# A change to a kernel

A Trainium2 kernel in raw Bass. Each change is traced through the code before it is run; then its result is given, and at the end why.

## The inputs

From the reference program:

~~~python
kernel_name = 'mk_vit_tower_cls_d1_tok_img768_r4_4bf7af'
~~~

The reference program's inputs, by name, type and shape:

~~~text
x: float32 [4, 3, 64, 64]
cls_tok: float32 [1, 1, 192]
L0_tok_W0: float32 [64, 48]
L0_tok_b0: float32 [64]
L0_tok_W1: float32 [64, 192]
L0_tok_b1: float32 [64]
L0_tok_W2: float32 [64, 768]
L0_tok_b2: float32 [64]
L0_tok_Wf: float32 [192, 192]
L0_tok_bf: float32 [192]
L0_tok_idx0: int32 [4096]
L0_tok_idx1: int32 [1024]
L0_tok_idx2: int32 [256]
L0_attn_w_qkv: float32 [192, 576]
L0_attn_w_proj: float32 [192, 192]
L0_attn_b_proj: float32 [192]
L0_ffn_router_w: float32 [192, 8]
L0_ffn_router_b: float32 [8]
L0_ffn_w1: float32 [8, 192, 512]
L0_ffn_w2: float32 [8, 192, 512]
L0_ffn_w3: float32 [8, 512, 192]
~~~

## The kernel

This version passes the check below. Parts that the changes do not touch are left out, as marked.

~~~python
from contextlib import ExitStack
import concourse.bass as bass
from concourse import mybir
ALU = mybir.AluOpType
ACT = mybir.ActivationFunctionType
AX_X = mybir.AxisListType.X
F32 = mybir.dt.float32
BF16 = mybir.dt.bfloat16
I32 = mybir.dt.int32
U32 = mybir.dt.uint32
B = 4
GRID = 64
CH = 3
GP = 16
N = GRID * GRID // GP
S = N + 1
C = 192
KH = C // 2
EMB = 64
H = 8
D = C // H
HG = 4
G = H // HG
HP = 32
GH = HG * D
P = 128
HALVES = N // P
TILES = B * HALVES + 1
CLS = TILES - 1
E = 8
HID = 512
HC = HID // P
ROW = C + 4
REG = (B * S + P - 1) // P * P
SLOTS = (B * S + E * (P - 1)) // P
STEPS = 4
assert (SLOTS - 3) % STEPS == 0
PAD_ROW = E * REG
NO_ROW = 1 << 20
EPS = 1e-5
SCALE = float(D) ** -0.5
G1 = 2
G2 = 8
N1, N2 = N // 4, N // 16
V0, V1, V2 = CH, CH * 4, CH * 16
L0, L1, L2 = GP * V0, GP * V1, GP * V2
GATHERS = GP // G2 + GP // G1 + HALVES * GP
COL1 = GP // G2
COL0 = COL1 + GP // G1
K_ID = 0
K_I1 = K_ID + P
K_MQ = K_I1 + 2 * HALVES * P
K_M8 = K_MQ + HG
K_SEL = K_M8 + G * H
K_E = K_SEL + G * P
K_BASE = K_E + E
K_TRI = K_BASE + E
K_ONE = K_TRI + P
K_J = K_ONE + P
NJ = REG // P
K_LE = K_J + E * NJ
K_S = K_LE + E * E
K_S128 = K_S + SLOTS * E
K_END = K_S128 + SLOTS
def build(nc, pix0, pix1, pix2, idx, lw, wft, lb, bf, cls_tok, wqkv, wproj, bproj, rw, rb, w1, w2, w3,
          consts, interp2, out):
    with ExitStack() as ctx:
        def sb(name, shape, dt=F32):
            return ctx.enter_context(nc.sbuf_tensor(name, shape, dt))
        area = sb("area", [P, 2 * H * HALVES * S])
        def carve(at, *shape):
            n = 1
            for size in shape[1:]:
                n *= size
            names = " ".join("abcd"[:len(shape) - 1])
            sizes = dict(zip("abcd", shape[1:]))
            return area[0:shape[0], at:at + n].rearrange(f"p ({names}) -> p {names}", **sizes), at + n
        def sem(name):
            return ctx.enter_context(nc.semaphore(name))
        scratch = nc.dram_tensor("routed_rows", (PAD_ROW + P, ROW), F32, kind="Internal").ap()
        psum = ctx.enter_context(nc.psum_tensor("psum", [P, 8, 512], F32))
        bank = [psum[:, i, :] for i in range(8)]
        k = sb("k", [P, K_END])
        ident = k[:, K_ID:K_ID + P]
        idx_sb = sb("idx_sb", [P, GATHERS], I32)
        lw_sb, at = carve(0, EMB, L0 + L1 + L2)
        wft_sb, at = carve(at, EMB, 3, C)
# ... lines 88 to 143 left out
        h1 = rows[:, :, 0:C]
        rows_i = rows[:, :, :].bitcast(I32)
        stat2 = sb("stat2", [P, 2, 6])
        vare = sb("vare", [P, TILES])
        xn2 = sb("xn2", [P, 2, C])
        xt2 = sb("xt2", [KH, 2, 2, P])
        logits = sb("logits", [P, 2, E])
        top = sb("top", [P, 2, E])
        topi = sb("topi", [P, 2, E], U32)
        ntop = sb("ntop", [P, 2])
        prob_e = sb("prob_e", [P, 2, E])
        prob_s = sb("prob_s", [P, 2])
        chosen = sb("chosen", [P, TILES, E], BF16)
        place = sb("place", [P, 2, E])
        place2 = sb("place2", [P, 2, E])
        pos = sb("pos", [P, TILES])
        pos_i = sb("pos_i", [P, TILES], I32)
        empty = sb("empty", [P, 1, ROW])
        slot_f = sb("slot_f", [1, 2, SLOTS])
        slot_g = sb("slot_g", [1, SLOTS])
        slot_i = sb("slot_i", [1, 2, SLOTS], I32)
        xs, at = carve(0, P, SLOTS * ROW)
        xs_i = xs[:, :].bitcast(I32)
        xn3, at = carve(at, P, C)
        xt3, at = carve(at, KH, 2, P)
        gate, at = carve(at, P, HID)
        hid, at = carve(at, P, HID)
        hid_t, at = carve(at, P, HC, P)
        o_bf = sb("o_bf", [P, C], BF16)
        y, at = carve(at, P, C)
        y_row = sb("y_row", [P, 1], U32)
        nt, at = carve(at, 1, E * NJ + 6 * E)
        upto, at = carve(at, 1, E * E + E)
        le, at = carve(at, 1, SLOTS * E)
        wle, at = carve(at, 1, SLOTS * E)
        idx_in, lw_in, wft_in, k_in, int2_in, small_in, wqkv_in, attn_w_in, rout_w_in = (
            sem(n) for n in ("idx_in", "lw_in", "wft_in", "k_in", "int2_in", "small_in", "wqkv_in", "attn_w_in",
                             "rout_w_in"))
        w_in = [sem(f"w{e}_in") for e in range(E)]
        px2_in, px1_in = sem("px2_in"), sem("px1_in")
        px0_in = [sem(f"px0_in{i}") for i in range(HALVES)]
# ... lines 185 to 205 left out
        lg_mm, lg_ready, ntop_ready, pexp_ready, prob_ready, chosen_ready, rank_mm, place_ready, pos_ready = (
            sem(n) for n in ("lg_mm", "lg_ready", "ntop_ready", "pexp_ready", "prob_ready", "chosen_ready", "rank_mm",
                             "place_ready", "pos_ready"))
        row_ids, empty_ready, empty_out, row_out, cnt_mm, slots_ready = (
            sem(n) for n in ("row_ids", "empty_ready", "empty_out", "row_out", "cnt_mm", "slots_ready"))
        xs_in, xn3_ready, xt3_t, xt3_ev, up_mm, gate_ready, hid_ready, hid_t_t, hid_t_ev, down_mm, obf_ready, y_ready = (
            sem(n) for n in ("xs_in", "xn3_ready", "xt3_t", "xt3_ev", "up_mm", "gate_ready", "hid_ready", "hid_t_t",
                             "hid_t_ev", "down_mm", "obf_ready", "y_ready"))
        y_out, dve_done, h1_ready = (sem(n) for n in ("y_out", "dve_done", "h1_ready"))
        block = ctx.enter_context(nc.Block())
        MISC = (6, 7)
        HEADS = B * H
        PLAN = []
        for b in range(B):
            prev, nxt = b > 0, b + 1 < B
            PLAN += [
                [("ct", b)] + [("rk", b - 2)] * (b > 1),
                [("f", G * b - 1)] * prev + [("q", G * (b + 1))] * nxt,
                [("k", G * (b + 1))] * nxt,
                [("pj", b - 1)] * prev,
                [("q", G * (b + 1) + 1)] * nxt,
                [("f", G * b)] + [("k", G * (b + 1) + 1)] * nxt,
                [("cs", b + 1)] * nxt + [("xr", b - 1)] * prev,
                [("lg", b - 1)] * prev,
            ]
        PLAN += [[("rk", B - 2)], [("f", G * B - 1)], [],
                 [(kind, b) for kind in ("pj", "xr", "lg", "rk") for b in (B - 1, B)] + [("cn", 0)]]
        TURN_LAG = 2
        VALUES_LAG = 6
        FIRST = [(kind, g) for g in range(G) for kind in ("q", "k")] + [("cs", 0)]
        SPARE = {task: bank[MISC[i % 2]] for i, task in enumerate(FIRST + sum(PLAN, []))}
        def after_slots(eng, signal, s, each=1):
            if not (isinstance(s, int) and s == 0):
                eng.wait_ge(signal, s * each)
        @block.sync
        def _(sp):
            sp.dma_start(idx_sb[:, :], idx).then_inc(idx_in, 16)
            sp.dma_start(lw_sb[:, :], lw).then_inc(lw_in, 16)
            sp.dma_start(wft_sb[:, :, :], wft).then_inc(wft_in, 16)
            sp.dma_start(tok_l[L0:P, :, :, :].rearrange("p b h n -> p (b h n)"), interp2).then_inc(int2_in, 16)
            sp.dma_start(wqkv_sb[:, :, :], wqkv.rearrange("(p t) n -> p t n", t=2)).then_inc(wqkv_in, 16)
            sp.dma_start(wproj_sb[:, :, :], wproj).then_inc(attn_w_in, 16)
            sp.dma_start(rw_sb[:, :, :], rw.rearrange("(p t) n -> p t n", t=2)).then_inc(rout_w_in, 16)
            sp.dma_start(rb_sb[:, :], rb.broadcast_to([P, E])).then_inc(rout_w_in, 16)
            sp.wait_ge(empty_ready, 1)
            sp.wait_ge(px0_in[1], 16 * GP)
            for e in range(E):
                sp.dma_start(scratch[e * REG:(e + 1) * REG, :].rearrange("(p t) c -> p t c", p=P),
                             empty[:, :, :].broadcast_to([P, REG // P, ROW])).then_inc(empty_out, 16)
            sp.dma_start(scratch[PAD_ROW:PAD_ROW + P, :], empty[:, 0, :]).then_inc(empty_out, 16)
            for e in range(E):
                for i, w in enumerate((w1, w2)):
                    at = (2 * e + i) * 2 * HID
                    sp.dma_start(w12_sb[:, at:at + 2 * HID],
                                 w[e].rearrange("(p t) n -> p (t n)", t=2)).then_inc(w_in[e], 16)
                sp.dma_start(w3_sb[:, e * HC * C:(e + 1) * HC * C],
                             w3[e].rearrange("(p t) n -> p (t n)", t=HC)).then_inc(w_in[e], 16)
            sp.wait_ge(slots_ready, 1)
            sp.wait_ge(row_out, 16 * TILES)
            def load_slot(s):
                first = sp.value_load(slot_i[0:1, 1, bass.ds(s, 1)], min_val=0, max_val=PAD_ROW)
                after_slots(sp, xs_in, s, 16)
                sp.dma_start(xs[:, bass.ds(s * ROW, ROW)], scratch[bass.ds(first, P), :]).then_inc(xs_in, 16)
            load_slot(0)
            with sp.Fori(1, SLOTS) as s:
                load_slot(s)
        def tiles(b):
            return (HALVES * b, HALVES, P) if b < B else (CLS, 1, B)
        @block.gpsimd
        def _(pool):
            def gather(dst, src, col, signal):
                pool.indirect_dma_start(
                    out=dst, out_offset=None, in_=src,
                    in_offset=bass.IndirectOffsetOnAxis(ap=idx_sb[:, col:col + 1].bitcast(U32), axis=0),
                ).then_inc(signal, 16)
            def inverse_deviation(dst, var, n, signal):
                pool.tensor_tensor(dst, var, half_neg[:, 0:n][0:dst.shape[0]], ALU.pow).then_inc(signal, 1)
            pool.wait_ge(idx_in, 16)
            for g in range(GP // G2):
                gather(px2[:, g, :], pix2, g, px2_in)
            for g in range(GP // G1):
                gather(px1[:, g, :], pix1, COL1 + g, px1_in)
            pool.wait_ge(prep, 2)
            pool.wait_ge(var1_ready, 1)
            inverse_deviation(rstd1[0:B, CLS:TILES], mv1[0:B, CLS, 1:2], 1, rstd1_ready)
            for g in range(GP):
                gather(px0[:, g, :], pix0, COL0 + g, px0_in[0])
            for g in range(GP):
                if g == 13:
                    pool.wait_ge(var1_ready, 2)
                    inverse_deviation(rstd1[:, 0:B], mv1[:, 0:B, 1], B, rstd1_ready)
                gather(px0[:, GP + g, :], pix0, COL0 + GP + g, px0_in[1])
            pool.iota(rows_i[:, 0:CLS, C + 3], [[S, B], [P, HALVES]], base=1,
                      channel_multiplier=1).then_inc(row_ids, 1)
            pool.iota(rows_i[0:B, CLS, C + 3:C + 4], [[0, 1]], base=0, channel_multiplier=S).then_inc(row_ids, 1)
            pool.wait_ge(var1_ready, 3)
            inverse_deviation(rstd1[:, B:2 * B], mv1[:, B:2 * B, 1], B, rstd1_ready)
            def scatter(t, n):
                pool.indirect_dma_start(
                    out=scratch, out_offset=bass.IndirectOffsetOnAxis(ap=pos_i[0:n, t:t + 1].bitcast(U32), axis=0),
                    in_=rows[0:n, t, :], in_offset=None).then_inc(row_out, 16)
            def row_deviations(b):
                pool.wait_ge(var2_ready, b + 1)
                t, n, m = tiles(b)
                inverse_deviation(rows[0:m, t:t + n, C + 1], vare[0:m, t:t + n], n, rstd2_ready)
            def send_rows(b):
                t, n, m = tiles(b)
                pool.wait_ge(pos_ready, b + 1)
                pool.wait_ge(rstd2_ready, b + 1)
                pool.wait_ge(row_ids, 2)
                if b == 0:
                    pool.wait_ge(empty_out, 16 * (E + 1))
                for i in range(n):
                    scatter(t + i, m)
            def spread_queries(n):
                b, g = divmod(n, G)
                pool.wait_ge(q_in, n + 1)
                if b >= 2:
                    pool.wait_ge(sc_mm, H * (b - 1))
                for h in range(HG):
                    pool.tensor_scalar(q_head[:, b % 2, g, h, :], q_sb[:, 0:N], k[0:GH, K_MQ + h:K_MQ + h + 1], None,
                                       ALU.mult).then_inc(q_ev, 1)
            work = {"q": spread_queries, "pj": row_deviations, "rk": send_rows}
            for kind, n in FIRST + sum(PLAN, []):
                if kind in work:
                    work[kind](n)
            for s in range(SLOTS):
                pool.wait_ge(y_ready, s + 1)
                pool.indirect_dma_start(out=out, out_offset=bass.IndirectOffsetOnAxis(ap=y_row[:, 0:1], axis=0),
                                        in_=y[:, :], in_offset=None, bounds_check=B * S - 1,
                                        oob_is_err=False).then_inc(y_out, 16)
            pool.wait_ge(y_out, 16 * SLOTS)
        def probs_in(eng, hh):
            eng.wait_ge(pt_dve, (hh + 2) // 2)
            if hh >= 1:
                eng.wait_ge(pt_act, (hh + 1) // 2)
        @block.tensor
        def _(pe):
            def mm(dst, lhs, rhs, first, last):
                return pe.matmul(dst, lhs, rhs, start=first, stop=last)
            pe.wait_ge(lw_in, 16)
            pe.wait_ge(wft_in, 16)
            rounds = [[(0, L0, 0)], [(L0 + (L1 // G1) * g, L1 // G1, 1) for g in range(G1)]]
            rounds += [[(L0 + L1 + (L2 // G2) * g, L2 // G2, 2) for g in (j, j + 1)] for j in range(0, G2, 2)]
            for r, work in enumerate(rounds):
                if r >= 2:
                    pe.wait_ge(cw_ev, r - 1)
                for i, (at, m, level) in enumerate(work):
                    last = mm(bank[MISC[r % 2]][0:m, i * C:(i + 1) * C], lw_sb[:, at:at + m], wft_sb[:, level, :],
                              True, True)
                last.then_inc(cw_mm, 1)
            pe.wait_ge(k_in, 16)
# ... lines 358 to 433 left out
            def queries_or_keys(kind, n, dst):
                b, g = divmod(n, G)
                at = (0 if kind == "q" else C) + g * GH
                for t in range(2):
                    last = mm(dst[0:GH, 0:S], wqkv_sb[:, t, at:at + GH], xt1[:, t, b, :], t == 0, t == 1)
                last.then_inc(q_mm if kind == "q" else k_mm, 1)
            def class_scores(b, dst):
                pe.wait_ge(qc_ev, G * (b + 1))
                pe.wait_ge(k_ev, G * (b + 1))
                for g in range(G):
                    last = mm(dst[0:H, 0:S], q_cls[:, b % 2, g, :], k_sb[:, b % 2, g, :], g == 0, g == G - 1)
                last.then_inc(csc_mm, 1)
            def class_turn(b, dst):
                pe.wait_ge(crp_ready, b + 1)
                for i in range(HALVES):
                    pe.transpose(dst[:, i * H:(i + 1) * H], probs_c[:, i * P:(i + 1) * P], ident[0:H, 0:H])
                for g in range(G):
                    last = mm(dst[:, 32 + 2 * g:34 + 2 * g], k[0:H, K_SEL + g * P:K_SEL + (g + 1) * P], rp_c[:, :],
                              True, True)
                last.then_inc(cp_t, 1)
            def scores(hh):
                b, h = divmod(hh, H)
                pe.wait_ge(q_ev, hh + 1)
                if h % HG == 0:
                    pe.wait_ge(k_ev, hh // HG + 1)
                if hh >= 2:
                    pe.wait_ge(exp_ready, 2 * (hh - 1))
                for i in range(HALVES):
                    last = mm(bank[2 * (hh % 2) + i][:, 0:S], q_head[:, b % 2, h // HG, h % HG, i * P:(i + 1) * P],
                              k_sb[:, b % 2, h // HG, :], True, True)
                last.then_inc(sc_mm, 1)
            def turn_probs(hh):
                h = hh % H
                pe.wait_ge(exp_ready, 2 * (hh + 1))
                if hh:
                    probs_in(pe, hh - 1)
                for i in range(HALVES):
                    for j in range(HALVES):
                        last = pe.transpose(bank[5][:, (j * HALVES + i) * P:(j * HALVES + i + 1) * P],
                                            probs[:, h, i, j * P:(j + 1) * P], ident)
                last.then_inc(p_t, 1)
# ... lines 475 to 487 left out
            def factors(n, dst):
                pe.wait_ge(rp_rows_ready, n + 1)
                for w in range(2):
                    for i in range(HALVES):
                        at = (w * HALVES + i) * P
                        last = pe.transpose(dst[:, at:at + P], rp_rows[:, w, i, :], ident)
                last.then_inc(rp_t, 1)
            def project(b, dst):
                if b < B:
                    pe.wait_ge(ot_ready, G * (b + 1))
                n = HALVES if b < B else 1
                for i in range(n):
                    for g in range(G):
                        lhs, m = (ot[:, b, g, i * P:(i + 1) * P], P) if b < B else (ot[:, :, g, N], B)
                        last = mm(dst[0:m, i * C:(i + 1) * C], lhs, wproj_sb[:, g, :], g == 0, g == G - 1)
                last.then_inc(proj_mm, 1)
            def turn_rows(b, dst):
                _, n, m = tiles(b)
                pe.wait_ge(xn2_ready, b + 1)
                for i in range(n):
                    for t in range(2):
                        last = pe.transpose(dst[0:KH, (i * 2 + t) * P:(i * 2 + t) * P + m], xn2[0:m, i, t:C:2],
                                            ident[0:m, 0:m])
                last.then_inc(xt2_t, 1)
            def route(b, dst):
                _, n, m = tiles(b)
                pe.wait_ge(xt2_ev, b + 1)
                for i in range(n):
                    for t in range(2):
                        last = mm(dst[0:m, i * E:(i + 1) * E], xt2[:, i, t, 0:m], rw_sb[:, t, :], t == 0, t == 1)
                last.then_inc(lg_mm, 1)
            def rank(b, dst):
                t0, n, m = tiles(b)
                pe.wait_ge(chosen_ready, b + 1)
                for i in range(n):
                    for before in range(t0 + i):
                        mm(dst[0:m, i * E:(i + 1) * E], one_bf[:, 0:m], chosen[:, before, :], before == 0, False)
                    last = mm(dst[0:m, i * E:(i + 1) * E], tri_bf[0:m, 0:m], chosen[0:m, t0 + i, :], t0 + i == 0, True)
                last.then_inc(rank_mm, 1)
            def count(_, dst):
                for t in range(TILES):
                    m = P if t < CLS else B
                    last = mm(dst[0:1, 0:E], one_bf[0:m, 0:1], chosen[0:m, t, :], t == 0, t == TILES - 1)
                last.then_inc(cnt_mm, 1)
            work = {
                "q": (lambda n, dst: queries_or_keys("q", n, dst), q_in), "k": (lambda n, dst: queries_or_keys("k", n, dst), k_ev),
                "cs": (class_scores, cexp_ready), "ct": (class_turn, cp_ev), "f": (factors, rp_ev),
                "pj": (project, h2_ready), "xr": (turn_rows, xt2_ev), "lg": (route, lg_ready), "rk": (rank, place_ready),
                "cn": (count, slots_ready),
            }
            last_turns = []
            def spare(kind, n):
                if len(last_turns) >= 2:
                    before, m = last_turns[-2]
                    pe.wait_ge(work[before][1], m + 1)
                last_turns.append((kind, n))
                work[kind][0](n, SPARE[kind, n])
            pe.wait_ge(rout_w_in, 16 * 2)
            pe.wait_ge(attn_w_in, 16 * 2)
            pe.wait_ge(consts_bf, 2)
            pe.wait_ge(v_ev, 2 * B)
            for task in FIRST:
                spare(*task)
            for hh in range(len(PLAN)):
                if hh < HEADS:
                    scores(hh)
                if TURN_LAG <= hh < HEADS + TURN_LAG:
                    turn_probs(hh - TURN_LAG)
                if hh >= VALUES_LAG and (hh - VALUES_LAG) % HG == 0:
                    values((hh - VALUES_LAG) // HG)
                for task in PLAN[hh]:
                    spare(*task)
            def slot_turn(s):
                pe.wait_ge(xn3_ready, s + 1)
                for t in range(2):
                    last = pe.transpose(bank[2][0:KH, t * P:(t + 1) * P], xn3[:, t:C:2], ident)
                last.then_inc(xt3_t, 1)
            def slot_up(s):
                e = pe.value_load(slot_i[0:1, 0, bass.ds(s, 1)], min_val=0, max_val=E - 1)
                pe.wait_ge(xt3_ev, s + 1)
                for i in range(2):
                    for t in range(2):
                        last = mm(bank[i][:, :], xt3[:, t, :],
                                  w12_sb[:, bass.ds(e * (4 * HID) + (i * 2 + t) * HID, HID)], t == 0, t == 1)
                last.then_inc(up_mm, 1)
            def slot_down(s):
                e = pe.value_load(slot_i[0:1, 0, bass.ds(s, 1)], min_val=0, max_val=E - 1)
                pe.wait_ge(hid_t_ev, s + 1)
                after_slots(pe, obf_ready, s)
                for c in range(HC):
                    last = mm(bank[4][:, 0:C], hid_t[:, c, :], w3_sb[:, bass.ds(e * (HC * C) + c * C, C)],
                              c == 0, c == HC - 1)
                last.then_inc(down_mm, 1)
            def slot_turn_hidden(s):
                pe.wait_ge(hid_ready, s + 1)
                for c in range(HC):
                    last = pe.transpose(bank[3][:, c * P:(c + 1) * P], hid[:, c:HID:HC], ident)
                last.then_inc(hid_t_t, 1)
            pe.wait_ge(slots_ready, 1)
            for e in range(E):
                pe.wait_ge(w_in[e], 16 * 3)
            slot_turn(0)
            slot_up(0)
            slot_turn(1)
            slot_turn_hidden(0)
            def slot_step(s):
                slot_up(s)
                slot_turn(s + 1)
                slot_down(s - 1)
                slot_turn_hidden(s)
            slot_step(1)
            with pe.Fori(0, (SLOTS - 3) // STEPS) as turn:
                for step in range(STEPS):
                    slot_step(turn * STEPS + 2 + step)
            slot_up(SLOTS - 1)
            slot_down(SLOTS - 2)
            slot_turn_hidden(SLOTS - 1)
            slot_down(SLOTS - 1)
        @block.scalar
        def _(act):
            act.dma_start(k[:, :], consts).then_inc(k_in, 16)
            act.dma_start(cls_x[:, :], cls_tok.broadcast_to([B, C])).then_inc(small_in, 16)
            act.dma_start(bf_sb[:, :], bf).then_inc(small_in, 16)
            act.dma_start(lb_sb[:, :], lb).then_inc(small_in, 16)
            act.dma_start(bproj_sb[:, :], bproj.broadcast_to([P, C])).then_inc(attn_w_in, 16)
            def copy(dst, src):
                return act.activation(dst, src, ACT.Copy)
            act.wait_ge(prep, 1)
            act.wait_ge(cw_mm, 1)
            copy(tok_r[0:L0, :], bank[MISC[0]][0:L0, 0:C]).then_inc(cw_ev, 1)
            act.wait_ge(cw_mm, 2)
            copy(c1[:, :, :], bank[MISC[1]][0:L1 // G1, 0:2 * C].rearrange("p (g c) -> p g c", g=2)).then_inc(cw_ev, 1)
            for j in range(G2 // 2):
                act.wait_ge(cw_mm, 3 + j)
                copy(c2[:, 2 * j:2 * j + 2, :],
                     bank[MISC[j % 2]][0:L2 // G2, 0:2 * C].rearrange("p (g c) -> p g c", g=2)).then_inc(cw_ev, 1)
            act.wait_ge(f2_mm, 1)
            copy(tok_r[EMB:P, :], bank[4][EMB:P, 0:C]).then_inc(f2_ev, 1)
# ... lines 626 to 628 left out
            def rows_turned(half, b):
                act.wait_ge(xt1_t, half * B + b + 1)
                copy(xt1[:, :, b, half * P:(half + 1) * P],
                     bank[MISC[b % 2]][0:KH, 0:2 * P].rearrange("p (t n) -> p t n", t=2)).then_inc(xt1_ev, 1)
            def values_made(half, b):
                act.wait_ge(v_mm, half * B + b + 1)
                copy(v_sb[:, b, half, :, 0:D],
                     bank[4 + b % 2][:, 0:C].rearrange("p (h d) -> p h d", h=H)).then_inc(v_ev, 1)
# ... lines 637 to 642 left out
            def queries(n, src):
                act.wait_ge(q_mm, n + 1)
                if n:
                    act.wait_ge(q_ev, HG * n)
                    act.wait_ge(qc_ev, n)
                act.activation(q_sb[:, :], src[0:GH, 0:S], ACT.Copy, scale=SCALE).then_inc(q_in, 1)
            def exps(hh):
                h = hh % H
                act.wait_ge(max_ready, hh + 1)
                if hh >= H:
                    act.wait_ge(p_t, hh - H + 1)
                    act.wait_ge(rp_ready, hh // HG - 1)
                for i in range(HALVES):
                    act.activation(probs[:, h, i, :], bank[2 * (hh % 2) + i][:, 0:S], ACT.Exp,
                                   bias=nmax[:, h, i:i + 1], accum_out=den[:, h, i:i + 1]).then_inc(exp_ready, 1)
            def turned_probs(hh):
                h = hh % H
                act.wait_ge(p_t, hh + 1)
                if hh >= H:
                    act.wait_ge(pv_mm, hh // HG - G + 1)
                copy(pt[:, h, :, 0:N], bank[5][:, :].rearrange("p (j n) -> p j n", j=2)).then_inc(pt_act, 1)
            def class_exps(b, src):
                act.wait_ge(cmax_ready, b + 1)
                if b:
                    act.wait_ge(cp_t, b)
                act.activation(probs_c[:, :], src[0:H, 0:S], ACT.Exp, bias=nmax_c[:, :],
                               accum_out=den_c[:, :]).then_inc(cexp_ready, 1)
            def factors(n, src):
                act.wait_ge(rp_t, n + 1)
                if n:
                    act.wait_ge(ot_ready, n)
                copy(rpt[:, :, 0:N], src[:, :].rearrange("p (w n) -> p w n", w=2)).then_inc(rp_ev, 1)
            def turned_rows(b, src):
                _, n, m = tiles(b)
                act.wait_ge(xt2_t, b + 1)
                if b:
                    act.wait_ge(lg_mm, b)
                src = src[0:KH, :].rearrange("p (i t n) -> p i t n", i=2, t=2)
                copy(xt2[:, 0:n, :, 0:m], src[:, 0:n, :, 0:m]).then_inc(xt2_ev, 1)
            def route_exps(b, _):
                _, n, m = tiles(b)
                act.wait_ge(ntop_ready, b + 1)
                if b:
                    act.wait_ge(prob_ready, b)
                for i in range(n):
                    act.activation(prob_e[0:m, i, :], logits[0:m, i, :], ACT.Exp, bias=ntop[0:m, i:i + 1],
                                   accum_out=prob_s[0:m, i:i + 1]).then_inc(pexp_ready, 1)
            work = {"q": queries, "cs": class_exps, "f": factors, "xr": turned_rows, "rk": route_exps}
            def tasks(plan):
                for kind, n in plan:
                    if kind in work:
                        work[kind](n, SPARE[kind, n])
            act.wait_ge(k_in, 16)
            tasks(FIRST)
            for hh in range(len(PLAN)):
                if hh < HEADS:
                    exps(hh)
                if TURN_LAG <= hh < HEADS + TURN_LAG and hh % 2 == 1:
                    turned_probs(hh - TURN_LAG)
                tasks(PLAN[hh])
            def slot_turned(s):
                act.wait_ge(xt3_t, s + 1)
                copy(xt3[:, :, :], bank[2][0:KH, 0:2 * P].rearrange("p (t n) -> p t n", t=2)).then_inc(xt3_ev, 1)
            def slot_gate(s):
                act.wait_ge(up_mm, s + 1)
                act.activation(gate[:, :], bank[0][:, :], ACT.Silu).then_inc(gate_ready, 1)
            def slot_result(s):
                act.wait_ge(down_mm, s + 1)
                after_slots(act, y_ready, s)
                copy(o_bf[:, :], bank[4][:, 0:C]).then_inc(obf_ready, 1)
            def slot_turned_hidden(s):
                act.wait_ge(hid_t_t, s + 1)
                copy(hid_t[:, :, :], bank[3][:, :].rearrange("p (c n) -> p c n", c=HC)).then_inc(hid_t_ev, 1)
            slot_turned(0)
            slot_gate(0)
            slot_turned(1)
            slot_turned_hidden(0)
            def slot_step(s):
                slot_gate(s)
                slot_turned(s + 1)
                slot_result(s - 1)
                slot_turned_hidden(s)
            slot_step(1)
            with act.Fori(0, (SLOTS - 3) // STEPS) as turn:
                for step in range(STEPS):
                    slot_step(turn * STEPS + 2 + step)
            slot_gate(SLOTS - 1)
            slot_result(SLOTS - 2)
            slot_turned_hidden(SLOTS - 1)
            slot_result(SLOTS - 1)
        @block.vector
        def _(dve):
            done = [0]
            def then(ins):
                done[0] += 1
                ins.then_inc(dve_done, 1)
                dve.wait_ge(dve_done, done[0])
            dve.memset(tok_r[:, :], 0.0).then_inc(prep, 1)
            dve.memset(half_neg[:, :], -0.5).then_inc(prep, 1)
            then(dve.memset(empty[:, :, :], 0.0))
            dve.memset(empty[:, :, C + 3:C + 4].bitcast(I32), NO_ROW).then_inc(empty_ready, 1)
            then(dve.memset(wv_pad[:, :, :, :], 0.0))
            dve.wait_ge(wqkv_in, 16)
            dve.memset(nmax[:, :, :], 0.0).then_inc(prep, 1)
            dve.tensor_copy(wv_pad[:, :, :, 0:D],
                            wqkv_sb[:, :, 2 * C:3 * C].rearrange("p t (h d) -> p t h d", h=H)).then_inc(prep, 1)
            dve.memset(v_sb[:, :, :, :, :], 0.0).then_inc(prep, 1)
            dve.wait_ge(k_in, 16)
            dve.tensor_copy(tri_bf[:, :], k[:, K_TRI:K_TRI + P]).then_inc(consts_bf, 1)
            dve.tensor_copy(one_bf[:, :], k[:, K_ONE:K_ONE + P]).then_inc(consts_bf, 1)
# ... lines 753 to 755 left out
            def residual(tile, t, m, src):
                dve.tensor_tensor(h1[0:m, tile, :], src, bproj_sb[0:m, :], ALU.add).then_inc(h1_ready, 1)
                then(dve.bn_stats(stat1[0:m, t, :], src))
                then(dve.bn_aggr(mv1[0:m, t, :], stat1[0:m, t, :]))
            def plus_eps(t, n, m):
                dve.tensor_scalar(mv1[0:m, t:t + n, 1], mv1[0:m, t:t + n, 1], EPS, None, ALU.add).then_inc(var1_ready, 1)
            def by_image(dst, src, signal):
                dve.tensor_copy(dst.rearrange("p b (g v) -> p g b v", g=src.shape[1]),
                                src.rearrange("p g (b v) -> p g b v", b=B)).then_inc(signal, 1)
            def turned(dst, groups, rows_n, wait, signal):
                dve.wait_ge(wait, 1)
                dve.tensor_copy(dst.rearrange("p g b m -> p b g m"),
                                bank[5][0:rows_n, :].rearrange("p (b g m) -> p b g m", b=B, g=groups)).then_inc(signal, 1)
# ... lines 769 to 802 left out
            def class_query(n, _):
                b, g = divmod(n, G)
                dve.wait_ge(q_in, n + 1)
                if b >= 2:
                    dve.wait_ge(csc_mm, b - 1)
                dve.tensor_scalar(q_cls[:, b % 2, g, :], k[0:GH, K_M8 + g * H:K_M8 + (g + 1) * H], q_sb[:, N:S],
                                  None, ALU.mult).then_inc(qc_ev, 1)
            def keys(n, src):
                b, g = divmod(n, G)
                dve.wait_ge(k_mm, n + 1)
                if b >= 2:
                    dve.wait_ge(sc_mm, H * (b - 1))
                    dve.wait_ge(csc_mm, b - 1)
                dve.tensor_copy(k_sb[:, b % 2, g, :], src[0:GH, 0:S]).then_inc(k_ev, 1)
            def class_max(b, src):
                dve.wait_ge(csc_mm, b + 1)
                if b:
                    dve.wait_ge(cexp_ready, b)
                dve.tensor_reduce(nmax_c[:, :], src[0:H, 0:S], AX_X, ALU.max, negate=True).then_inc(cmax_ready, 1)
            def class_factors(b):
                dve.wait_ge(cexp_ready, b + 1)
                if b:
                    dve.wait_ge(cp_t, b)
                then(dve.reciprocal(rp_c[:, 0:1], den_c[:, :]))
                dve.tensor_scalar(rp_c[:, 1:2], probs_c[:, N:S], rp_c[:, 0:1], None, ALU.mult).then_inc(crp_ready, 1)
            def class_turned(b, src):
                dve.wait_ge(cp_t, b + 1)
                dve.tensor_copy(rpc[:, b % 2, :, :],
                                src[:, 32:32 + 2 * G].rearrange("p (g w) -> p g w", g=G)).then_inc(rpc_ready, 1)
                if b:
                    dve.wait_ge(col_ready, b)
                dve.tensor_copy(col[:, :, :], src[:, 0:HALVES * H].rearrange("p (j h) -> p j h", j=HALVES))\
                   .then_inc(cp_ev, 1)
            def class_columns(b):
                dve.wait_ge(cp_ev, b + 1)
                if b:
                    dve.wait_ge(pv_mm, G * b)
                dve.tensor_copy(pt[:, :, :, N].rearrange("p h j -> p j h"), col[:, :, :]).then_inc(col_ready, 1)
            def maxes(hh):
                h = hh % H
                dve.wait_ge(sc_mm, hh + 1)
                if hh >= H:
                    dve.wait_ge(exp_ready, 2 * (hh - H + 1))
                at = 2 * (hh % 2)
                dve.tensor_reduce(nmax[:, h, :], psum[:, at:at + HALVES, 0:S], AX_X, ALU.max, negate=True)\
                   .then_inc(max_ready, 1)
            def turned_probs(hh):
                h = hh % H
                dve.wait_ge(p_t, hh + 1)
                if hh >= H:
                    dve.wait_ge(pv_mm, hh // HG - G + 1)
                dve.tensor_copy(pt[:, h, :, 0:N], bank[5][:, :].rearrange("p (j n) -> p j n", j=2)).then_inc(pt_dve, 1)
            def ratios(n):
# ... lines 856 to 858 left out
                if n:
                    dve.wait_ge(rp_t, n)
                then(dve.reciprocal(rp[:, 0, :, heads], den[:, heads, :].rearrange("p h i -> p i h")))
                dve.tensor_tensor(rp[:, 1, :, heads], rp[:, 0, :, heads],
                                  probs[:, heads, :, N].rearrange("p h i -> p i h"), ALU.mult).then_inc(rp_ready, 1)
# ... lines 864 to 867 left out
            def finish_group(n):
                b, g = divmod(n, G)
                dve.wait_ge(rp_ev, n + 1)
                dve.wait_ge(rpc_ready, b + 1)
                then(dve.tensor_copy(rpt[:, :, N], rpc[:, b % 2, g, :]))
                dve.wait_ge(pv_mm, n + 1)
                if n:
# ... lines 875 to 879 left out
            def second_residual(b, src):
                t, n, m = tiles(b)
                dve.wait_ge(proj_mm, b + 1)
                dve.tensor_tensor(rows[0:m, t:t + n, 0:C], src[0:m, 0:n * C].rearrange("p (i c) -> p i c", i=n),
                                  h1[0:m, t:t + n, :], ALU.add).then_inc(h2_ready, 1)
                dve.wait_ge(h2_ready, b + 1)
                for i in range(n):
                    then(dve.bn_stats(stat2[0:m, i, :], rows[0:m, t + i, 0:C]))
                    then(dve.bn_aggr(rows[0:m, t + i, C:C + 2], stat2[0:m, i, :]))
                dve.tensor_scalar(vare[0:m, t:t + n], rows[0:m, t:t + n, C + 1], EPS, None, ALU.add)\
                   .then_inc(var2_ready, 1)
            def second_norm(b):
                t, n, m = tiles(b)
                dve.wait_ge(rstd2_ready, b + 1)
                if b:
                    dve.wait_ge(xt2_t, b)
                for i in range(n):
                    last = dve.tensor_scalar(xn2[0:m, i, :], rows[0:m, t + i, 0:C], rows[0:m, t + i, C:C + 1],
                                             rows[0:m, t + i, C + 1:C + 2], ALU.subtract, ALU.mult)
                last.then_inc(xn2_ready, 1)
            def choose(b, src):
# ... lines 901 to 907 left out
                for i in range(n):
                    last = dve.max(top[0:m, i, :], logits[0:m, i, :])
                then(last)
                dve.tensor_scalar(ntop[0:m, 0:n], top[0:m, 0:n, 0], -1.0, None, ALU.mult).then_inc(ntop_ready, 1)
                for i in range(n):
                    last = dve.max_index(topi[0:m, i, :], top[0:m, i, :], logits[0:m, i, :])
                then(last)
                for i in range(n):
                    last = dve.tensor_scalar(chosen[0:m, t + i, :], k[0:m, K_E:K_E + E], topi[0:m, i, 0:1], None,
                                             ALU.is_equal)
                last.then_inc(chosen_ready, 1)
            def place_rows(b, src):
# ... lines 920 to 924 left out
                dve.wait_ge(place_ready, b + 1)
                then(dve.tensor_tensor(place2[0:m, 0:n, :], place[0:m, 0:n, :], chosen[0:m, t:t + n, :], ALU.mult))
                then(dve.tensor_reduce(pos[0:m, t:t + n], place2[0:m, 0:n, :], AX_X, ALU.add))
                dve.wait_ge(pexp_ready, min(HALVES * (b + 1), TILES))
                dve.reciprocal(rows[0:m, t:t + n, C + 2], prob_s[0:m, 0:n]).then_inc(prob_ready, 1)
                dve.tensor_copy(pos_i[0:m, t:t + n], pos[0:m, t:t + n]).then_inc(pos_ready, 1)
            def fill_slots(_, src):
                dve.wait_ge(cnt_mm, 1)
                one = k[0:1, :]
                def grid(at, a, c):
                    return one[:, at:at + a * c].rearrange("p (a c) -> p a c", a=a)
                over = nt[:, 0:E * NJ].rearrange("p (a c) -> p a c", a=E)
                n_slots, step, end = (nt[:, E * NJ + i * E:E * NJ + (i + 1) * E] for i in range(3))
                then(dve.tensor_tensor(over, src[0:1, 0:E].unsqueeze(2).broadcast_to([1, E, NJ]), grid(K_J, E, NJ),
                                       ALU.is_gt))
                then(dve.tensor_reduce(n_slots, over, AX_X, ALU.add))
                sums = upto[:, 0:E * E].rearrange("p (a c) -> p a c", a=E)
                then(dve.tensor_tensor(sums, n_slots.unsqueeze(1).broadcast_to([1, E, E]), grid(K_LE, E, E), ALU.mult))
                then(dve.tensor_reduce(end, sums, AX_X, ALU.add))
                le_g = le[:, :].rearrange("p (a c) -> p a c", a=SLOTS)
                then(dve.tensor_tensor(le_g, end.unsqueeze(1).broadcast_to([1, SLOTS, E]), grid(K_S, SLOTS, E),
                                       ALU.is_le))
                then(dve.tensor_reduce(slot_f[:, 0, :], le_g, AX_X, ALU.add))
                then(dve.tensor_scalar(step, n_slots, -float(P), float(REG), ALU.mult, ALU.add))
                wle_g = wle[:, :].rearrange("p (a c) -> p a c", a=SLOTS)
                then(dve.tensor_tensor(wle_g, le_g, step.unsqueeze(1).broadcast_to([1, SLOTS, E]), ALU.mult))
                then(dve.tensor_reduce(slot_f[:, 1, :], wle_g, AX_X, ALU.add))
                then(dve.tensor_tensor(slot_g[:, :], slot_f[:, 1, :], one[:, K_S128:K_S128 + SLOTS], ALU.add))
                dve.tensor_scalar(slot_i[:, 0, :], slot_f[:, 0, :], float(E - 1), None, ALU.min)
                dve.tensor_scalar(slot_i[:, 1, :], slot_g[:, :], float(PAD_ROW), None, ALU.min).then_inc(slots_ready, 1)
            work = {"q": class_query, "k": keys, "cs": class_max, "ct": class_turned,
                    "pj": second_residual, "lg": choose, "rk": place_rows, "cn": fill_slots}
            dve.wait_ge(rout_w_in, 16 * 2)
            for kind, n in FIRST:
                work[kind](n, SPARE[kind, n])
            class_factors(0)
            for hh in range(len(PLAN)):
                if hh < HEADS:
                    maxes(hh)
                if hh < HEADS - 1 and hh % H == 7:
                    class_factors(hh // H + 1)
                if TURN_LAG <= hh < HEADS + TURN_LAG and hh % 2 == 0:
                    turned_probs(hh - TURN_LAG)
                if HG <= hh <= HEADS and hh % HG == 0:
                    ratios(hh // HG - 1)
                if hh >= VALUES_LAG and (hh - VALUES_LAG) % HG == 0:
                    finish_group((hh - VALUES_LAG) // HG)
                if hh < HEADS and hh % H == 3:
                    class_columns(hh // H)
                if H < hh < HEADS and hh % H == 5:
                    second_norm(hh // H - 1)
                for kind, n in PLAN[hh]:
                    if kind == "xr" and hh > HEADS:
                        second_norm(n)
                    if kind in work:
                        work[kind](n, SPARE[kind, n])
            def slot_norm(s):
                dve.wait_ge(xs_in, (s + 1) * 16)
                after_slots(dve, xt3_t, s)
                dve.tensor_scalar(xn3[:, :], xs[:, bass.ds(s * ROW, C)], xs[:, bass.ds(s * ROW + C, 1)],
                                  xs[:, bass.ds(s * ROW + C + 1, 1)], ALU.subtract, ALU.mult).then_inc(xn3_ready, 1)
            def slot_hidden(s):
                dve.wait_ge(gate_ready, s + 1)
                after_slots(dve, hid_t_t, s)
                dve.tensor_tensor(hid[:, :], gate[:, :], bank[1][:, :], ALU.mult).then_inc(hid_ready, 1)
            def slot_rows(s):
                dve.wait_ge(obf_ready, s + 1)
                after_slots(dve, y_out, s, 16)
                dve.tensor_copy(y_row[:, :], xs_i[:, bass.ds(s * ROW + C + 3, 1)])
                dve.scalar_tensor_tensor(out=y[:, :], in0=o_bf[:, :], scalar=xs[:, bass.ds(s * ROW + C + 2, 1)],
                                         in1=xs[:, bass.ds(s * ROW, C)], op0=ALU.mult, op1=ALU.add)\
                   .then_inc(y_ready, 1)
            slot_norm(0)
            slot_norm(1)
            slot_hidden(0)
            def slot_step(s):
                slot_norm(s + 1)
                slot_hidden(s)
                slot_rows(s - 1)
            slot_step(1)
            with dve.Fori(0, (SLOTS - 3) // STEPS) as turn:
                for step in range(STEPS):
                    slot_step(turn * STEPS + 2 + step)
            slot_hidden(SLOTS - 1)
            slot_rows(SLOTS - 2)
            slot_rows(SLOTS - 1)
def shape_constants():
    import numpy as np
    k = np.zeros((P, K_END), np.float32)
    p = np.arange(P)
    k[:, K_ID:K_ID + P] = np.eye(P)
    def interpolation(m):
        at = np.clip((np.arange(N) + 0.5) * (m / N) - 0.5, 0.0, m - 1)
        lo = np.floor(at).astype(int)
        w = np.zeros((m, N), np.float32)
        np.add.at(w, (lo, np.arange(N)), 1.0 - (at - lo))
        np.add.at(w, (np.minimum(lo + 1, m - 1), np.arange(N)), at - lo)
        return w
    w1, w2 = interpolation(N1), interpolation(N2)
    for odd in range(2):
        k[odd * N1:(odd + 1) * N1, K_I1 + odd * N:K_I1 + (odd + 1) * N] = w1
    for h in range(HG):
        k[h * D:(h + 1) * D, K_MQ + h] = 1.0
        for g in range(G):
            k[h * D:(h + 1) * D, K_M8 + g * H + g * HG + h] = 1.0
    for g in range(G):
        for h in range(HG):
            k[g * HG + h, K_SEL + g * P + h * HP:K_SEL + g * P + (h + 1) * HP] = 1.0
    k[:, K_E:K_E + E] = np.arange(E)
    k[:, K_BASE:K_BASE + E] = np.arange(E) * REG
    k[:, K_TRI:K_TRI + P] = p[:, None] < p[None, :]
    k[:, K_ONE:K_ONE + P] = 1.0
    k[0, K_J:K_J + E * NJ] = np.tile(np.arange(NJ) * P, E)
    k[0, K_LE:K_LE + E * E] = (np.arange(E)[None, :] <= np.arange(E)[:, None]).ravel()
    k[0, K_S:K_S + SLOTS * E] = np.repeat(np.arange(SLOTS), E)
    k[0, K_S128:K_S128 + SLOTS] = np.arange(SLOTS) * P
    two = np.zeros((P - L0, B, N), np.float32)
    for b in range(B):
        two[EMB - L0 + b * N2:EMB - L0 + (b + 1) * N2, b] = w2
    return k, two.reshape(P - L0, B * N)
def kernel(x, cls_tok, L0_tok_W0, L0_tok_b0, L0_tok_W1, L0_tok_b1, L0_tok_W2, L0_tok_b2, L0_tok_Wf, L0_tok_bf,
           L0_tok_idx0, L0_tok_idx1, L0_tok_idx2, L0_attn_w_qkv, L0_attn_w_proj, L0_attn_b_proj, L0_ffn_router_w,
           L0_ffn_router_b, L0_ffn_w1, L0_ffn_w2, L0_ffn_w3):
    import concourse.bacc as bacc
    import numpy as np
    from concourse.bass_utils import run_bass_kernel_spmd
    x = np.asarray(x)
    def patches(p):
        n = GRID // p
        t = x.reshape(B, CH, n, p, n, p).transpose(2, 4, 0, 3, 5, 1)
        return t.reshape(n * n, B * p * p * CH)
    idx0, idx1, idx2 = (np.asarray(a) for a in (L0_tok_idx0, L0_tok_idx1, L0_tok_idx2))
    idx = np.concatenate([
# ... lines 1058 to 1077 left out
    args = [nc.dram_tensor(name, a.shape, mybir.dt.from_np(a.dtype), kind="ExternalInput").ap()
            for name, a in arrays.items()]
    out = nc.dram_tensor("out", (B * S, C), F32, kind="ExternalOutput").ap()
    build(nc, *args, out)
    got = run_bass_kernel_spmd(nc, [arrays], core_ids=[0]).results[0]["out"]
    return got.reshape(B, S, C)
~~~

## The check

Each version is built for the chip and then run in the instruction-level simulator with its race detector on. The run must end, and the outputs must be finite and agree with the reference within bounds. A version can fail by a data race, a semaphore race, a deadlock, NaN or inf, wrong values, a read of memory that it has not written, or a refusal by the build. The simulator fills memory that was never written with NaN and refuses most reads of bytes that still belong to an earlier tile. The race detector takes semaphore waits and drains, with what follows from them, as order. Queue order serves between TensorE's matmuls and transposes, except in the row-tile case below; on another engine it does not order a compute instruction's write after an earlier compute instruction's read, whatever the distance. It also counts as data races, when nothing orders them, two engines on one PSUM bank and 32-partition quadrant, reads included; two matmuls from different row tiles of one tiling mode into one bank and quadrant; and two Pool instructions in which different Q7 cores both read or both write the same 16 partitions, the cores being counted from each operand's start partition. A wait on an engine's compute instruction covers its earlier compute instructions. Most reads of SBUF or PSUM bytes last written under another tensor's name are refused, padding included.

## Change 1, to the kernel above

~~~diff
--- before.py
+++ after.py
@@ -33,8 +33,9 @@
 ROW = C + 4
 REG = (B * S + P - 1) // P * P
 SLOTS = (B * S + E * (P - 1)) // P
-STEPS = 4
-assert (SLOTS - 3) % STEPS == 0
+MIN_SLOTS = (B * S + P - 1) // P
+STEPS = 3
+assert (MIN_SLOTS - 3) % STEPS == 0
 PAD_ROW = E * REG
 NO_ROW = 1 << 20
 EPS = 1e-5
@@ -161,7 +162,7 @@
         empty = sb("empty", [P, 1, ROW])
         slot_f = sb("slot_f", [1, 2, SLOTS])
         slot_g = sb("slot_g", [1, SLOTS])
-        slot_i = sb("slot_i", [1, 2, SLOTS], I32)
+        slot_i = sb("slot_i", [1, 3, SLOTS], I32)
         xs, at = carve(0, P, SLOTS * ROW)
         xs_i = xs[:, :].bitcast(I32)
         xn3, at = carve(at, P, C)
@@ -237,6 +238,14 @@
         def after_slots(eng, signal, s, each=1):
             if not (isinstance(s, int) and s == 0):
                 eng.wait_ge(signal, s * each)
+        def used_slots(eng):
+            eng.wait_ge(slots_ready, 1)
+            return eng.value_load(slot_i[0:1, 2, 0:1], min_val=MIN_SLOTS, max_val=SLOTS)
+        def when_used(eng, used, s, step, then=None):
+            with eng.If(used > s):
+                state = step(s, then)
+                if s + 1 < SLOTS:
+                    when_used(eng, used, s + 1, step, state)
         @block.sync
         def _(sp):
             sp.dma_start(idx_sb[:, :], idx).then_inc(idx_in, 16)
@@ -329,12 +338,16 @@
             for kind, n in FIRST + sum(PLAN, []):
                 if kind in work:
                     work[kind](n)
-            for s in range(SLOTS):
+            def slot_out(s, _=None):
                 pool.wait_ge(y_ready, s + 1)
                 pool.indirect_dma_start(out=out, out_offset=bass.IndirectOffsetOnAxis(ap=y_row[:, 0:1], axis=0),
                                         in_=y[:, :], in_offset=None, bounds_check=B * S - 1,
                                         oob_is_err=False).then_inc(y_out, 16)
-            pool.wait_ge(y_out, 16 * SLOTS)
+            used = used_slots(pool)
+            for s in range(MIN_SLOTS):
+                slot_out(s)
+            when_used(pool, used, MIN_SLOTS, slot_out)
+            pool.wait_ge(y_out, used * 16)
         def probs_in(eng, hh):
             eng.wait_ge(pt_dve, (hh + 2) // 2)
             if hh >= 1:
@@ -562,16 +575,16 @@
                 for t in range(2):
                     last = pe.transpose(bank[2][0:KH, t * P:(t + 1) * P], xn3[:, t:C:2], ident)
                 last.then_inc(xt3_t, 1)
-            def slot_up(s):
-                e = pe.value_load(slot_i[0:1, 0, bass.ds(s, 1)], min_val=0, max_val=E - 1)
+            def expert_of(s):
+                return pe.value_load(slot_i[0:1, 0, bass.ds(s, 1)], min_val=0, max_val=E - 1)
+            def slot_up(s, e):
                 pe.wait_ge(xt3_ev, s + 1)
                 for i in range(2):
                     for t in range(2):
                         last = mm(bank[i][:, :], xt3[:, t, :],
                                   w12_sb[:, bass.ds(e * (4 * HID) + (i * 2 + t) * HID, HID)], t == 0, t == 1)
                 last.then_inc(up_mm, 1)
-            def slot_down(s):
-                e = pe.value_load(slot_i[0:1, 0, bass.ds(s, 1)], min_val=0, max_val=E - 1)
+            def slot_down(s, e):
                 pe.wait_ge(hid_t_ev, s + 1)
                 after_slots(pe, obf_ready, s)
                 for c in range(HC):
@@ -583,26 +596,34 @@
                 for c in range(HC):
                     last = pe.transpose(bank[3][:, c * P:(c + 1) * P], hid[:, c:HID:HC], ident)
                 last.then_inc(hid_t_t, 1)
-            pe.wait_ge(slots_ready, 1)
+            used = used_slots(pe)
             for e in range(E):
                 pe.wait_ge(w_in[e], 16 * 3)
+            def slot_step(s, experts):
+                before, e = experts
+                slot_up(s, e)
+                following = None
+                if not isinstance(s, int) or s + 1 < SLOTS:
+                    slot_turn(s + 1)
+                slot_down(s - 1, before)
+                if not isinstance(s, int) or s + 1 < SLOTS:
+                    following = e, expert_of(s + 1)
+                slot_turn_hidden(s)
+                return following
             slot_turn(0)
-            slot_up(0)
+            experts = expert_of(0), expert_of(1)
+            slot_up(0, experts[0])
             slot_turn(1)
             slot_turn_hidden(0)
-            def slot_step(s):
-                slot_up(s)
-                slot_turn(s + 1)
-                slot_down(s - 1)
-                slot_turn_hidden(s)
-            slot_step(1)
-            with pe.Fori(0, (SLOTS - 3) // STEPS) as turn:
+            experts = slot_step(1, experts)
+            slot_step(2, experts)
+            with pe.Fori(0, (MIN_SLOTS - 3) // STEPS) as turn:
+                experts = expert_of(turn * STEPS + 2), expert_of(turn * STEPS + 3)
                 for step in range(STEPS):
-                    slot_step(turn * STEPS + 2 + step)
-            slot_up(SLOTS - 1)
-            slot_down(SLOTS - 2)
-            slot_turn_hidden(SLOTS - 1)
-            slot_down(SLOTS - 1)
+                    experts = slot_step(turn * STEPS + 3 + step, experts)
+            experts = expert_of(MIN_SLOTS - 1), expert_of(MIN_SLOTS)
+            when_used(pe, used, MIN_SLOTS, slot_step, experts)
+            slot_down(used - 1, expert_of(used - 1))
         @block.scalar
         def _(act):
             act.dma_start(k[:, :], consts).then_inc(k_in, 16)
@@ -713,23 +734,24 @@
             def slot_turned_hidden(s):
                 act.wait_ge(hid_t_t, s + 1)
                 copy(hid_t[:, :, :], bank[3][:, :].rearrange("p (c n) -> p c n", c=HC)).then_inc(hid_t_ev, 1)
+            used = used_slots(act)
             slot_turned(0)
             slot_gate(0)
             slot_turned(1)
             slot_turned_hidden(0)
-            def slot_step(s):
+            def slot_step(s, _=None):
                 slot_gate(s)
-                slot_turned(s + 1)
+                if not isinstance(s, int) or s + 1 < SLOTS:
+                    slot_turned(s + 1)
                 slot_result(s - 1)
                 slot_turned_hidden(s)
             slot_step(1)
-            with act.Fori(0, (SLOTS - 3) // STEPS) as turn:
+            slot_step(2)
+            with act.Fori(0, (MIN_SLOTS - 3) // STEPS) as turn:
                 for step in range(STEPS):
-                    slot_step(turn * STEPS + 2 + step)
-            slot_gate(SLOTS - 1)
-            slot_result(SLOTS - 2)
-            slot_turned_hidden(SLOTS - 1)
-            slot_result(SLOTS - 1)
+                    slot_step(turn * STEPS + 3 + step)
+            when_used(act, used, MIN_SLOTS, slot_step)
+            slot_result(used - 1)
         @block.vector
         def _(dve):
             done = [0]
@@ -950,6 +972,7 @@
                 then(dve.tensor_tensor(wle_g, le_g, step.unsqueeze(1).broadcast_to([1, SLOTS, E]), ALU.mult))
                 then(dve.tensor_reduce(slot_f[:, 1, :], wle_g, AX_X, ALU.add))
                 then(dve.tensor_tensor(slot_g[:, :], slot_f[:, 1, :], one[:, K_S128:K_S128 + SLOTS], ALU.add))
+                dve.tensor_copy(slot_i[:, 2, 0:1], end[:, E - 1:E])
                 dve.tensor_scalar(slot_i[:, 0, :], slot_f[:, 0, :], float(E - 1), None, ALU.min)
                 dve.tensor_scalar(slot_i[:, 1, :], slot_g[:, :], float(PAD_ROW), None, ALU.min).then_inc(slots_ready, 1)
             work = {"q": class_query, "k": keys, "cs": class_max, "ct": class_turned,
@@ -994,20 +1017,22 @@
                 dve.scalar_tensor_tensor(out=y[:, :], in0=o_bf[:, :], scalar=xs[:, bass.ds(s * ROW + C + 2, 1)],
                                          in1=xs[:, bass.ds(s * ROW, C)], op0=ALU.mult, op1=ALU.add)\
                    .then_inc(y_ready, 1)
+            used = used_slots(dve)
             slot_norm(0)
             slot_norm(1)
             slot_hidden(0)
-            def slot_step(s):
-                slot_norm(s + 1)
+            def slot_step(s, _=None):
+                if not isinstance(s, int) or s + 1 < SLOTS:
+                    slot_norm(s + 1)
                 slot_hidden(s)
                 slot_rows(s - 1)
             slot_step(1)
-            with dve.Fori(0, (SLOTS - 3) // STEPS) as turn:
+            slot_step(2)
+            with dve.Fori(0, (MIN_SLOTS - 3) // STEPS) as turn:
                 for step in range(STEPS):
-                    slot_step(turn * STEPS + 2 + step)
-            slot_hidden(SLOTS - 1)
-            slot_rows(SLOTS - 2)
-            slot_rows(SLOTS - 1)
+                    slot_step(turn * STEPS + 3 + step)
+            when_used(dve, used, MIN_SLOTS, slot_step)
+            slot_rows(used - 1)
 def shape_constants():
     import numpy as np
     k = np.zeros((P, K_END), np.float32)
~~~

### Trace

1. The diff in order:
- Constants: `MIN_SLOTS` added, `STEPS` 4 to 3, and the assert moved to `MIN_SLOTS`.
- `slot_i` grows from `[1, 2, SLOTS]` to `[1, 3, SLOTS]` int32.
- `used_slots` waits on `slots_ready` and loads a register. `when_used` builds nested `If`s.
- Pool: `slot_out` runs for 9 slots and then under `If`s; the last wait on `y_out` becomes `used * 16`.
- PE: expert loads become `expert_of` and are passed on. The peel covers steps 1 and 2, then a loop, `If`s and a tail (banks 0 to 4; `xt3_t`, `up_mm`, `hid_t_t`, `down_mm`).
- ACT: the same shape (`xt3_ev`, `gate_ready`, `obf_ready`, `hid_t_ev`).
- DVE `fill_slots`: a new copy to `slot_i[:, 2, 0:1]`.
- DVE slots: the same shape (`xn3_ready`, `hid_ready`, `y_ready`).

2. Constants. N = 4096/16 = 256, S = 257, B*S = 1028. REG = 1152, NJ = 9, and SLOTS = 2044//128 = 15. MIN_SLOTS = 1155//128 = 9, and (9-3) % 3 = 0, which gives 2 trips of 3 steps. The loop covers s = 3..8, and the peel covers 0, 1 and 2. The `If`s start at 9, so there is no gap or overlap.

3. Is the loaded count right? `over` compares each count with 0, 128, ..., 1024, so its sum is ceil(count/128). The greatest count is 1028, and 9 thresholds suffice for it. `K_LE` is 1 where column <= row, so `end` is an inclusive running sum and `end[:, E - 1:E]` is the total. Every row has one first choice unless tied logits behave oddly; `choose` is partly left out. The counts then sum to 1028, so the total is at least ceil(1028/128) = 9. It is at most (1028 + 8*127)//128 = 15. Both limits equal the `min_val` and `max_val` given to `value_load`.

4. The new write: `dve.tensor_copy(slot_i[:, 2, 0:1], end[:, E - 1:E])`. It is `[1,1]` fp32 to `[1,1]` int32 in SBUF, with small exact integers. `end` lies at `nt[88:96]` of a tile of 72+48 = 120 columns and was completed through `then(...)`. No later DVE write in `fill_slots` touches `end`. The next two instructions write rows 0 and 1 of `slot_i`, disjoint from row 2. The last of them carries `.then_inc(slots_ready, 1)`, and a wait on it covers the earlier ones. Only element 0 of row 2 is written, and only element 0 is loaded. The growth is 60 bytes per partition.

5. Can the early wait for `slots_ready` on Pool, ACT or PE starve DVE? Pool takes it after its whole PLAN, including every `send_rows`. ACT takes it after its PLAN tasks. PE takes it after `("cn", 0)`, where the old wait stood. DVE takes it after it has issued `fill_slots`. What `fill_slots` needs (`cnt_mm`) comes from PE before PE's wait. No cycle arises.

6. Do skipped slots lose rows? For s >= total, `le_g` counts 8, and the start is 9216 - 128*total + 128*s >= 9216 = PAD_ROW, clamped to PAD_ROW. Those slots hold only the `empty` row with `NO_ROW`, which the bounds check discards. Every real row lies in a slot below the total, so skipping loses nothing.

7. PE experts by hand. Before step 1 the pair is (e0, e1). Step 1 does up(1, e1), turn(2), down(0, e0), loads e2 and does turn_hidden(1). Step 2 uses (e1, e2): up(2), turn(3), down(1).
- Trip 0 reloads (e2, e3): s = 3 does up(3, e3) and down(2, e2), then s = 4 and s = 5 follow.
- Trip 1 reloads `expert_of(5)`, `expert_of(6)` and covers 6, 7, 8. Its last load is index 9, inside 15.
- After the loop (e8, e9) is loaded. `If(used > 9)` does up(9, e9) and down(8, e8), and nesting hands on (e9, e10).
- At s = 14, `s + 1 < SLOTS` is false: no turn(15), no load, no recursion.

The tail is `slot_down(used - 1, expert_of(used - 1))`. For used = 9 it is down(8), and the loop ended with down(7). For used = 15 it is down(14) after down(13). Values loaded inside an `If` are consumed only there or deeper, and the tail loads its own.

8. Do the four engines agree about the look-ahead slot? Take used = 12. Step 11 makes DVE run `slot_norm(12)`, PE `slot_turn(12)` and ACT `slot_turned(12)`. The norm waits `xs_in >= 208`, which SP supplies because it still loads all 15 slots. It waits `xt3_t >= 12`, supplied by turn(11). PE waits `xn3_ready >= 13` and ACT waits `xt3_t >= 13`; both are met. Nobody runs up(12), gate(12) or hidden(12). At used = 15 all three omit the look-ahead by the same guard. Closed.

9. Tail waits with used = 12. down(11) waits `hid_t_ev >= 12` (ACT step 11) and `obf_ready >= 11` (`slot_result(10)` in ACT step 11). `slot_result(11)` waits `down_mm >= 12` and `y_ready >= 11`. `slot_rows(11)` waits `obf_ready >= 12` and `y_out >= 176`. Pool issued slots 0..8 and 9..11 and waits 192. Each is met exactly, and the peak of 240 at used = 15 is the old total.

10. Does something lose its order at the seams?
- Bank 1: up(s+1) overwrites what `slot_hidden(s)` reads; PE ran turn_hidden(s) first, which waits `hid_ready >= s + 1`.
- Bank 0: up(s+1) waits `xt3_ev >= s + 2`, and ACT issues gate(s) before turned(s+1).
- Bank 4: the `obf_ready` wait covers it.
- Bank 2: turn(s+1) follows up(s), whose `xt3_ev` wait covers ACT's read.
- Bank 3: turn_hidden(s) follows down(s-1), which waited `hid_t_ev >= s`.
- `hid_t`: rewritten after turn_hidden(s), which PE issues after down(s-1). The Trainium skill's TensorE matmul page says matmuls start and complete in program order.
- `xt3`: turned(used) waits for turn(used), behind up(used-1).
- `gate`: gate(s+1) waits for up(s+1), which is behind `hid_ready`.

11. SP's last load. With used below 14, no engine waits for the final `xs_in` increment, whereas DVE once waited 240. The DMA writes `xs` slot 14, which nobody touches afterwards: the tail reads stop at used - 1. `nt`, `le` and `y` are carved beyond `xs`. No conflicting access exists. How the block's end treats an outstanding DMA is not printed.

12. Register operands. `used - 1` runs over 8..14, so `ds((used - 1) * ROW + C + 3, 1)` ends at 2940 = 15*196, inside `xs`. `wait_ge` already took expressions in the old loops. `If` and `value_load` on Pool, ACT and DVE are new uses. The Trainium skill gives each engine its own instruction stream and sequencer. All branches test the same unchanging value.

13. Weighing. No count, order or value fault was found. The riskiest new access is the five-engine dependence on `slot_i[0:1, 2, 0:1]` (PE, ACT, DVE and Pool load it, DVE writes it); it is closed by the `.then_inc(slots_ready, 1)` on the later DVE instruction. What remains is the builder's treatment of nested `If`s and the unawaited last load. The forecast is that it passes.

Verdict before the run: it passes the check (chance of passing: 82 in 100).

### Result

The version failed with a semaphore race.

~~~text
SemaphoreRace: The program ends on core 0 but no engine of the core is ordered after these semaphore increments. Wait for each on core 0 before the program ends (a plain Pool drain also waits for Pool's own DMAs):
  semaphore $201 xs_in: SP (I-144) (incremented it to 240)
~~~

## Why change 1 failed

Another version passed the same check. Against the failing version (the hunks that bear on the fault; 6 others are left out):

~~~diff
--- before.py
+++ after.py
@@ -278,6 +281,7 @@
             load_slot(0)
             with sp.Fori(1, SLOTS) as s:
                 load_slot(s)
+            sp.wait_ge(xs_in, 16 * SLOTS)
         def tiles(b):
             return (HALVES * b, HALVES, P) if b < B else (CLS, 1, B)
         @block.gpsimd
~~~

SP still loads every slot: `with sp.Fori(1, SLOTS) as s: load_slot(s)` runs to s = 14, and each load increments `xs_in` by 16. Before load 14, `after_slots(sp, xs_in, s, 16)` waits for 14*16 = 224, so the first fourteen increments are awaited. The fifteenth takes `xs_in` to 240, the value in the message.

In the starting kernel DVE awaited it: its loop reached `slot_step(13)`, whose `slot_norm(14)` waits `xs_in >= 240`. After the change, `when_used` runs step 13 only for `used > 13`. With used from 9 to 13, the highest DVE wait is (used + 1)*16, at most 224. No engine is then ordered after 240. The message does not print `used`, but its complaint implies at most 13.

`sp.wait_ge(xs_in, 16 * SLOTS)` waits for exactly 15*16 = 240 on every path. It is a real cure, because the full increment means that the load has landed.

For the chip the case is unclear. The late load fills `xs` columns that nothing reads in this run. The Trainium skill's DMA page requires a semaphore to be 0 at its first DMA use, and a late increment could upset that for a following run. Not run.

The trace in hindsight. Step 11 reached the exact place: "With used below 14, no engine waits for the final `xs_in` increment, whereas DVE once waited 240". It then asked only whether memory was touched, answered "No conflicting access exists", and left program end as unprinted. Step 13 counted the "unawaited last load" as a leftover risk and forecast a pass.

That assumed that harmless data makes an unawaited increment harmless. The code pointed the other way. Pool ends with `pool.wait_ge(y_out, used * 16)`, a wait that guards no later access of Pool's and serves only completion. SP had no counterpart after its loop. The check also lists a semaphore race apart from a data race, so the absence of a conflicting access did not settle it, although the rule for program end is spelled out by the message.

Step 13 also speaks of a "five-engine dependence" on `slot_i[0:1, 2, 0:1]`. Four engines load it (PE, ACT, DVE and Pool), and DVE is also the writer. SP never reads row 2.

To carry over. When a change makes the consumers' trip count depend on data while a DMA producer keeps its fixed count, compare the producer's final semaphore value with the highest wait on the shortest path. A DMA increment that no engine is ordered after at program end fails this check even if nobody reads the data.
